# A change to a kernel

A Trainium2 kernel in raw Bass. Each change is traced through the code before it is run; then its result is given, and at the end why.

## The inputs

The reference program's inputs, by name, type and shape:

~~~text
L0_attn_x: float32 [2, 512, 256]
L0_attn_Wq: float32 [2048, 256]
L0_attn_Wk: float32 [2048, 256]
L0_attn_Wv: float32 [2048, 256]
L0_attn_Wo: float32 [256, 2048]
L0_ffn_router_w: float32 [32, 256]
L0_ffn_gate_w: float32 [32, 96, 256]
L0_ffn_up_w: float32 [32, 96, 256]
L0_ffn_down_w: float32 [32, 256, 96]
L1_attn_w_norm: float32 [256]
L1_attn_W_in: float32 [256, 1024]
L1_attn_conv_w: float32 [4, 512]
L1_attn_conv_b: float32 [512]
L1_attn_W_xp: float32 [512, 160]
L1_attn_W_dt: float32 [128, 512]
L1_attn_b_dt: float32 [512]
L1_attn_A_log: float32 [512, 16]
L1_attn_D: float32 [512]
L1_attn_W_out: float32 [512, 256]
L1_ffn_gate_cp: float32 [2033]
L1_ffn_up_cp: float32 [2033]
L1_ffn_down_cp: float32 [2033]
L2_attn_nu_log: float32 [32]
L2_attn_theta_log: float32 [32]
L2_attn_B_re: float32 [32, 256]
L2_attn_B_im: float32 [32, 256]
L2_attn_C_re: float32 [256, 32]
L2_attn_C_im: float32 [256, 32]
L2_attn_D: float32 [256]
L2_ffn_lut: float32 [16]
L2_ffn_gate_idx: int32 [688, 256]
L2_ffn_up_idx: int32 [688, 256]
L2_ffn_down_idx: int32 [256, 688]
L3_attn_w_q: float32 [256, 2048]
L3_attn_b_q: float32 [2048]
L3_attn_w_k: float32 [256, 2048]
L3_attn_b_k: float32 [2048]
L3_attn_w_v: float32 [256, 2048]
L3_attn_b_v: float32 [2048]
L3_attn_w_o: float32 [2048, 256]
L3_attn_b_o: float32 [256]
L3_ffn_router_scale: float32 [256]
L3_ffn_gate_w: float32 [256, 8]
L3_ffn_gate_up: float32 [8, 256, 512]
L3_ffn_down: float32 [8, 256, 256]
L3_ffn_per_expert_scale: float32 [8]
~~~

## The kernel

This version passes the check below. Parts that the changes do not touch are left out, as marked.

~~~python
from contextlib import ExitStack
import numpy as np
import concourse.bass as bass
from concourse import mybir
FP32 = mybir.dt.float32
FP32R = mybir.dt.float32r
BF16 = mybir.dt.bfloat16
INT32 = mybir.dt.int32
ACT = mybir.ActivationFunctionType
ALU = mybir.AluOpType
AXIS = mybir.AxisListType
P = 128
BATCH, T, D = 2, 512, 256
# ... lines 14 to 18 left out
QK_SCALE = float(HD) ** -0.5
# ... lines 20 to 22 left out
GROUPS = 8
F0 = E0 * I0 // GROUPS
F3 = E3 * I3 // GROUPS
CH, NS, RANK, TAPS = 512, 16, 128, 4
KC = CH // P
# ... lines 28 to 40 left out
        self.sem = ctx.enter_context(nc.semaphore(name))
        self.base = 0
    def at(self, n):
        return self.base + n
# ... lines 45 to 54 left out
    def all(self, instruction):
        self.link(instruction)
        self.wait()
class Machine:
    def __init__(self, nc, ctx, dram):
        self.nc, self.ctx, self.dram = nc, ctx, dram
        self.signals = {}
        sb = lambda name, shape, dt=FP32: ctx.enter_context(nc.sbuf_tensor(name, shape, dt))
# ... lines 63 to 83 left out
        self.banks = ctx.enter_context(nc.psum_tensor("banks", [P, 6, 512], FP32))
    def hold_parts(self, stage_ctx):
        sb = self.local(stage_ctx)
        self.xnT_parts_of[1] = [sb(f"xnT_{part}1", [P, KD, T], FP32R) for part in ("high", "low")]
    def hold_projection(self, stage_ctx):
        sb = self.local(stage_ctx)
# ... lines 90 to 96 left out
    def sig(self, name):
        if name not in self.signals:
            self.signals[name] = Signal(self.nc, self.ctx, name)
        return self.signals[name]
# ... lines 101 to 150 left out
def transition(m, ctx):
    nc, dram = m.nc, m.dram
    sb = m.local(ctx)
# ... lines 154 to 172 left out
    def scalar(act):
        act.wait_ge(loaded.sem, loaded.at(16 * len(constants)))
        chain = Chain(act, act_chain)
# ... lines 176 to 183 left out
        nc.scalar.activation(lru[:, 7:8], lru[:, 6:7], ACT.Exp, scale=-1.0).then_inc(lru_act.sem, 1)
# ... lines 185 to 191 left out
        chain = Chain(dve, lru_chain)
# ... lines 193 to 220 left out
def powers(m, ctx):
    nc, lru = m.nc, m.lru
    sb = m.local(ctx)
# ... lines 224 to 226 left out
    def gpsimd(pool):
        chain = Chain(pool, lru_chain)
        multiply = lambda out, a, b: nc.gpsimd.tensor_tensor(out, a, b, ALU.mult)
# ... lines 230 to 252 left out
        sb = m.local(ctx)
        self.m = m
        self.rows = sb("spline_rows", [P, 8, 3, D])
        self.loaded, self.chain = m.sig("points_loaded"), m.sig("pool_chain")
# ... lines 257 to 269 left out
        chain = Chain(pool, self.chain)
# ... lines 271 to 294 left out
class RowsBeside:
    def __init__(self, spline, bank):
        self.m, self.rows, self.bank = spline.m, spline.rows, bank
        self.turned, self.stored = self.m.sig("rows_turned"), self.m.sig("turned_stored")
    def tensor(self, pe, n, half):
        nc, m = self.m.nc, self.m
        if n or half:
            pe.wait_ge(self.stored.sem, self.stored.at(2 * n + half))
# ... lines 303 to 308 left out
    def scalar(self, act, n, half):
# ... lines 310 to 312 left out
        if half:
            src = m.banks[:, self.bank, 0:2 * P].rearrange("p (k c) -> p k c", k=KD)
            nc.scalar.activation(m.spline_down[:, 2 * q:2 * q + 2, side * P:(side + 1) * P], src, ACT.Copy)\
              .then_inc(self.stored.sem, 1)
# ... lines 317 to 322 left out
        last.then_inc(self.stored.sem, 1)
# ... lines 324 to 326 left out
class TableWeights:
    LINKS = 4 + 4 + 4
    def __init__(self, m, sb, first, lent=None):
        self.m, self.at = m, first
# ... lines 331 to 339 left out
        self.loaded, self.chain = m.sig("table_loaded"), m.sig("table_chain")
# ... lines 341 to 345 left out
    def start(self, sp):
        sp.dma_start(self.table[:], self.m.dram["lut"].broadcast_to([P, LUT])).then_inc(self.loaded.sem, 16)
# ... lines 348 to 351 left out
    def part(self, dve, g, par, pair, quarter):
        nc, chain = self.m.nc, Chain(dve, self.chain, self.LINKS * g)
        carry = lambda n: nc.vector.memset(self.carrier[:, n:n + 1], 0.0)
        chain.n = (0, 4, 4, 8)[quarter]
# ... lines 356 to 360 left out
        if quarter == 1:
            chain.wait()
            dve.sem_inc(self.read.sem, 1)
            dve.sem_inc(self.bits_ready.sem, 1)
# ... lines 365 to 404 left out
class Norm:
    def __init__(self, m, b, layer, banks, xn_free=None):
        self.m, self.b, self.layer, self.banks, self.xn_free = m, b, layer, banks, xn_free
        self.x, self.xnT, self.parts, self.rms = m.x_of[b], m.xnT_of[b], m.xnT_parts_of[b], m.rms_of[b]
        self.split = layer != 1
# ... lines 410 to 417 left out
        self.chain = None
    def stats(self, dve):
        m, nc = self.m, self.m.nc
        self.chain = chain = Chain(dve, self.ln_chain)
# ... lines 422 to 443 left out
    def scale(self, dve):
        m, nc, chain = self.m, self.m.nc, self.chain
# ... lines 446 to 467 left out
    def store(self, act, k):
        nc, bank = self.m.nc, self.m.banks[:, self.banks[k], :]
# ... lines 470 to 479 left out
    def add_input(self, pool):
        pool.wait_ge(self.normed.sem, self.normed.at(NT))
        self.m.nc.gpsimd.tensor_tensor(self.x[:], self.x[:], self.m.xn[:], ALU.add).then_inc(self.added.sem, 1)
# ... lines 483 to 570 left out
        sb = self.sb = m.local(ctx)
# ... lines 572 to 592 left out
def attention(m, layer, ctx, spline=None, ahead=None, buffers=None, norm_here=False):
# ... lines 594 to 612 left out
    sb, QK, VALUES = buffers.sb, buffers.QK, buffers.VALUES
# ... lines 614 to 633 left out
        b, at = SCORE_AT[i]
# ... lines 635 to 637 left out
    def turned_tile(k, of=None):
# ... lines 639 to 643 left out
    def high_qk(act, par, use):
        act.wait_ge(loaded[par].sem, loaded[par].at(16 * use))
        nc.scalar.activation(parts[par][0][:, 0:QK], raw[par][:, 0:QK], ACT.Copy).then_inc(qk_split_high.sem, 1)
    def high_values(act, par, use):
        act.wait_ge(values_loaded[par].sem, values_loaded[par].at(16 * use))
        nc.scalar.activation(values_parts[par][0][:], raw_values[par][:], ACT.Copy).then_inc(values_high.sem, 1)
# ... lines 650 to 676 left out
    def first_scalar(act):
        high_qk(act, 0, 1)
        high_values(act, 0, 1)
        nc.scalar.activation(parts[0][0][:, QK:], raw[0][:, QK:], ACT.Copy).then_inc(wo_high.sem, 1)
# ... lines 681 to 701 left out
    def tensor(pe):
# ... lines 703 to 801 left out
        pe.sem_inc(added.sem, 1)
# ... lines 803 to 828 left out
    def vector(dve):
# ... lines 830 to 845 left out
        def turn_rest(h, chain):
# ... lines 847 to 851 left out
            nc.vector.tensor_tensor(qkT[0:64], rot[:], qk_psum[0:64], ALU.add).then_inc(qk_ready.sem, 1)
# ... lines 853 to 858 left out
        def softmax(h, chain, next_turned=False):
# ... lines 860 to 925 left out
    def scalar(act):
        def spread_rest(h):
            if rotary:
                act.wait_ge(qk_projected.sem, qk_projected.at(2 * h + 2))
                nc.scalar.activation(qkT[64:P], qk_psum[64:P], ACT.Copy).then_inc(qk_rest_ready.sem, 1)
# ... lines 931 to 935 left out
        def store_v(n, half, par):
            act.wait_ge(v_projected.sem, v_projected.at(n + 1))
            out = v[par][:, 2 * half:2 * half + 2].rearrange("p t c -> p (t c)")
            nc.scalar.activation(out, v_psum, ACT.Copy).then_inc(v_ready.sem, 1)
        def exponentials(h):
            act.wait_ge(max_ready.sem, max_ready.at(h + 1))
            for i in (3, 2, 1, 0):
                last = nc.scalar.activation(prob_tile(i), score_tile(i), ACT.Exp, bias=neg_max[:, i:i + 1],
                                            scale=QK_SCALE, accum_out=row_sum[:, i:i + 1])
# ... lines 945 to 950 left out
        def store_y(h):
            act.wait_ge(attended.sem, attended.at(h + 1))
            if rotary:
                nc.scalar.activation(yT[:], v_psum, ACT.Copy, scale=1.0 / 3.0).then_inc(y_ready.sem, 1)
            else:
                nc.scalar.activation(yT[:], v_psum, ACT.Identity, bias=bias_of(h, 2)).then_inc(y_ready.sem, 1)
        def high_wo(h, par):
            act.wait_ge(added.sem, added.at(h))
            nc.scalar.activation(parts[par][0][:, QK:], raw[par][:, QK:], ACT.Copy).then_inc(wo_high.sem, 1)
# ... lines 960 to 1037 left out
        self.multiply, self.turn, self.add, self.activate = multiply, turn, add, activate
        self.store_turned, self.store_low, self.gate, self.close = store_turned, store_low, gate, close
        self.act_out, self.hidden = act_out, hidden
def gated_mlp_engines(m, shape, sb, first_bank, gate_up, down, scale_of, split, turned_banks=2, lent=None):
    nc = m.nc
    gate_done, gated, hidden_ready = m.sig("gate_up_done"), m.sig("gated"), m.sig("hidden_ready")
    hidden_turned, hiddenT_ready, added = m.sig("hidden_turned"), m.sig("hiddenT_ready"), m.sig("group_added")
    F, R = shape.cols, len(shape.rows)
    if lent is None:
        act_out = [sb(f"act_out{i}", [P, F])[:] for i in range(2)]
        hidden = [sb(f"hidden{i}", [P, F])[:] for i in range(2)]
        hiddenT = [sb(f"hiddenT{i}", [P, R, P], FP32R if split else FP32)[:] for i in range(2)]
        hiddenT_low = [sb(f"hiddenT_low{i}", [P, R, P], FP32R)[:] for i in range(2)] if split else None
    else:
        act_out, hidden, hiddenT, hiddenT_low = lent
# ... lines 1053 to 1062 left out
    def multiply(t, par, gpar):
        gate, up, both = gate_up_psum(par)
        if split:
            outs = [both] if both is not None else [gate, up]
            for w, out in enumerate(outs):
                for k in range(KD):
                    left = [part[:, k, t * P:(t + 1) * P] for part in m.xnT_parts]
                    right = [part if both is not None else part[:, w] for part in gate_up(gpar, k)]
                    last = exact_product(nc, out, left, right, k == 0, k == KD - 1)
            last.then_inc(gate_done.sem, 1)
            return
        if both is not None:
            for k in range(KD):
                last = nc.tensor.matmul(both, m.xnT[:, k, t * P:(t + 1) * P], gate_up(gpar, k),
                                        start=k == 0, stop=k == KD - 1)
        else:
            for w, out in enumerate((gate, up)):
                for k in range(KD):
                    last = nc.tensor.matmul(out, m.xnT[:, k, t * P:(t + 1) * P], gate_up(gpar, k)[:, w],
                                            start=k == 0, stop=k == KD - 1)
        last.then_inc(gate_done.sem, 1)
    def turn(pe, n, par, bank=None):
        bank = par if bank is None else bank
        pe.wait_ge(hidden_ready.sem, hidden_ready.at(n + 1))
# ... lines 1087 to 1092 left out
    def add(pe, n, t, par, gpar):
        pe.wait_ge(hiddenT_ready.sem, hiddenT_ready.at(n + 1))
        if split:
            pe.wait_ge(low_ready.sem, low_ready.at(n + 1))
            for r, rows in enumerate(shape.rows):
                left = [hiddenT[par][0:rows, r], hiddenT_low[par][0:rows, r]]
                last = exact_product(nc, m.acc_tile(t), left, [part[0:rows] for part in down(gpar, r)],
                                     False, False, skip_group_check=True)
            last.then_inc(added.sem, 1)
            return
        for r, rows in enumerate(shape.rows):
            last = nc.tensor.matmul(m.acc_tile(t), hiddenT[par][0:rows, r], down(gpar, r)[0:rows],
                                    start=False, stop=False, skip_group_check=True)
        last.then_inc(added.sem, 1)
    def activate(act, n, par):
        act.wait_ge(gate_done.sem, gate_done.at(n + 1))
        nc.scalar.activation(act_out[par], gate_up_psum(par)[0], shape.act).then_inc(gated.sem, 1)
    def store_turned(act, n, par, bank=None):
        bank = par if bank is None else bank
# ... lines 1112 to 1125 left out
    def gate(dve, n, g, t, par):
# ... lines 1127 to 1136 left out
        last.then_inc(hidden_ready.sem, 1)
# ... lines 1138 to 1148 left out
def mixture(m, layer, ctx, table_at=None, buffers=None, rows=None, norm=None):
# ... lines 1150 to 1152 left out
    F, R = shape.cols, len(shape.rows)
# ... lines 1154 to 1160 left out
    ITEMS = NT * GROUPS
# ... lines 1162 to 1166 left out
    sb = m.local(ctx)
# ... lines 1168 to 1184 left out
    multiply, turn, add = mlp.multiply, mlp.turn, mlp.add
# ... lines 1186 to 1194 left out
    def load_router(sp):
        sp.dma_start(router[:], router_dram).then_inc(loaded.sem, 16)
        if layer == 3:
            sp.dma_start(router_scale[:], m.dram["router_scale"]).then_inc(loaded.sem, 16)
            sp.dma_start(per_expert[:], m.dram["per_expert"].broadcast_to([P, E])).then_inc(loaded.sem, 16)
# ... lines 1200 to 1229 left out
    def tensor(pe):
        pe.sem_inc(added.sem, 1)
# ... lines 1232 to 1266 left out
        chain = Chain(dve, dve_chain)
# ... lines 1268 to 1276 left out
        chain = chains[0]
# ... lines 1278 to 1295 left out
    def vector(dve):
# ... lines 1297 to 1299 left out
        chain = chains[0]
# ... lines 1301 to 1330 left out
        for n in range(ITEMS - TAIL, ITEMS):
# ... lines 1332 to 1335 left out
    def high_gu(act, g, gpar, use):
        act.wait_ge(experts_loaded[gpar].sem, experts_loaded[gpar].at(use))
        nc.scalar.activation(parts[gpar][0][:, 0:GU], raw[gpar][:, 0:GU], ACT.Copy)\
          .then_inc(gu_high.sem, 1)
    def high_down(act, g, gpar):
        if not (isinstance(g, int) and g < 2):
            act.wait_ge(added.sem, added.at(NT * (g - 1) + 1))
        nc.scalar.activation(parts[gpar][0][:, GU:], raw[gpar][:, GU:], ACT.Copy)\
# ... lines 1344 to 1349 left out
    def scalar(act):
        def step_act(n, c, pair, final=False):
            if not (final and n == ITEMS - 1):
# ... lines 1353 to 1380 left out
        for n in range(ITEMS - TAIL, ITEMS):
            step_act(n, n % UNROLL, n // UNROLL, final=n >= ITEMS - UNROLL)
        if norm:
            norm.scalar(act, norm.phases - 1)
    def gpsimd(pool):
        def low(columns, high, split, g, gpar):
            pool.wait_ge(high.sem, high.at(g + 1))
            nc.gpsimd.tensor_tensor(parts[gpar][1][:, columns], raw[gpar][:, columns],
                                    parts[gpar][0][:, columns].bitcast(FP32), ALU.subtract)\
              .then_inc(split.sem, 1)
# ... lines 1391 to 1422 left out
    return Stage(close, sync, tensor, vector, scalar, gpsimd), ahead, (added, ITEMS + 1)
def state_space(m, b, ctx, norm, load_in):
# ... lines 1425 to 1431 left out
    dt_done, dt_taken, softplus_step, logged = (m.sig("dt_done"), m.sig("dt_taken"), m.sig("softplus_step"),
                                                m.sig("softplus_logged"))
# ... lines 1434 to 1439 stand in the diff
                                             m.sig("z_gated"))
    y_taken, gated_y, joined = m.sig("y_taken"), m.sig("gated_y"), m.sig("joined")
    multiplied, bent, hidden_ready = m.sig("gate_up_done"), m.sig("gated"), m.sig("hidden_ready")
    dve_chain = m.sig("dve_chain")
    DECAYS, INFLOWS, PRODUCTS = 2, 4, 3
# ... lines 1445 to 1465 stand in the diff
        NORM_VECTOR[48] = norm.scale_again
# ... lines 1467 to 1473 left out
    sb = m.local(ctx)
    u, silu_z = sb("u", [P, KC, T]), sb("silu_z", [P, KC, T])
    delta, du = sb("delta", [P, KC, T]), sb("du", [P, KC, T])
    Bs, Cs = sb("Bs", [P, NS, T]), sb("Cs", [P, NS, T])
    rings = sb("rings", [P, INFLOWS + PRODUCTS, T])
    inflow, product = rings[:, 0:INFLOWS], rings[:, INFLOWS:]
    state = sb("state", [P, 3, T])
# ... lines 1481 to 1502 stand in the diff
        sp.dma_start(w_xp, dram["w_xp"]).then_inc(xp_loaded.sem, 16)
# ... lines 1504 to 1506 left out
    def tensor(pe):
        def project(out, column, done):
            for k in range(KD):
                last = nc.tensor.matmul(out, m.w_in[:, k, column * P:(column + 1) * P], m.xmT[k],
                                        start=k == 0, stop=k == KD - 1)
# ... lines 1512 to 1541 stand in the diff
                for k in range(KD):
                    last = nc.tensor.matmul(out, m.spline_gu[:, k, w, f * P:(f + 1) * P], m.xnT[:, k, half],
                                            start=k == 0, stop=k == KD - 1)
            last.then_inc(multiplied.sem, 1)
        def add(i):
            pe.wait_ge(hidden_ready.sem, hidden_ready.at(i + 1))
            for t in range(2):
                nc.tensor.matmul(m.acc_tile(i % 2 * 2 + t), hidden[i % 2][:, t * P:(t + 1) * P],
                                 m.spline_down[:, i // 2], start=False, stop=False, skip_group_check=True)
        def join(c):
            if c == 0:
                pe.wait_ge(out_loaded.sem, out_loaded.at(16))
            pe.wait_ge(gated_y.sem, gated_y.at(c + 1))
            for t in range(NT):
# ... lines 1556 to 1561 stand in the diff
            project(x_psum(c), c, x_projected)
        clear_acc(m, pe)
        pe.wait_ge(xp_loaded.sem, xp_loaded.at(16))
        for k in range(KC):
            pe.wait_ge(u_ready.sem, u_ready.at(k + 1))
            last = to_bc(k)
            if k == KC - 1:
# ... lines 1569 to 1571 left out
        pe.wait_ge(loaded.sem, loaded.at(16 * len(loads)))
        pe.wait_ge(dt_in.sem, dt_in.at(1))
# ... lines 1574 to 1587 stand in the diff
                pe.wait_ge(y_taken.sem, y_taken.at(c - 1))
# ... lines 1589 to 1606 stand in the diff
                pe.wait_ge(z_taken.sem, z_taken.at(KC))
# ... lines 1608 to 1613 stand in the diff
        def take_x(c):
            act.wait_ge(x_projected.sem, x_projected.at(c + 1))
            nc.scalar.activation(conv[:, c], x_psum(c), ACT.Identity, scale=vec[:, c, TAPS - 1:TAPS],
                                 bias=vec[:, c, 4:5]).then_inc(first_tap.sem, 1)
# ... lines 1618 to 1624 stand in the diff
        def relu_dt(c):
            nc.scalar.activation(delta[:, c], dt_psum(c), ACT.Relu, bias=vec[:, c, 5:6]).then_inc(dt_taken.sem, 1)
        def exp_dt(c, step):
            act.wait_ge(softplus_step.sem, softplus_step.at(step))
            nc.scalar.activation(du[:, c], du[:, c], ACT.Exp, scale=-1.0).then_inc(softplus_step.sem, 1)
        def ln_dt(c, step):
            act.wait_ge(softplus_step.sem, softplus_step.at(step))
            nc.scalar.activation(du[:, c], du[:, c], ACT.Ln, bias=1.0).then_inc(logged.sem, 1)
# ... lines 1633 to 1641 left out
        nc.scalar.preload_act_table_set("natural_log_exp_and_others")
        act.wait_ge(loaded.sem, loaded.at(16 * len(loads)))
# ... lines 1644 to 1654 stand in the diff
                act.wait_ge(delta_ready.sem, delta_ready.at(c + 1))
            act.wait_ge(scanned.sem, scanned.at(step + 1))
            if step == 1:
                act.wait_ge(dt_taken.sem, dt_taken.at(1))
            nc.scalar.activation(decay_psum(step), delta[:, c], ACT.Exp, scale=A[:, c, n:n + 1])\
              .then_inc(decay_ready.sem, 1)
# ... lines 1661 to 1671 stand in the diff
                relu_dt(RELU_AT[step])
            if step in EXP_AT:
                exp_dt(EXP_AT[step], 6)
            if step in LN_AT:
                ln_dt(LN_AT[step], 5 + LN_AT[step])
            if step == TABLE_AT:
                nc.scalar.preload_act_table_set("exp_and_others")
            if step in Z_BEND:
                z = Z_BEND[step]
                act.wait_ge(z_projected.sem, z_projected.at(z + 1))
                if z < 2:
                    nc.scalar.activation(silu_z[:, z], z_psum, ACT.Tanh, scale=0.5).then_inc(z_bent.sem, 1)
                else:
                    nc.scalar.activation(silu_z[:, z], z_psum, ACT.Copy).then_inc(z_taken.sem, 1)
# ... lines 1686 to 1691 left out
        for c in (2, 3):
            act.wait_ge(z_taken.sem, z_taken.at(KC))
            nc.scalar.activation(silu_z[:, c], silu_z[:, c], ACT.Silu).then_inc(z_gated.sem, 1)
    def vector(dve):
        chain = Chain(dve, dve_chain)
        dve.wait_ge(vec_loaded.sem, vec_loaded.at(16))
        for c in range(KC):
            dve.wait_ge(first_tap.sem, first_tap.at(c + 1))
            for j in range(TAPS - 2, -1, -1):
                back = TAPS - 1 - j
                last = nc.vector.scalar_tensor_tensor(conv[:, c, back:], x_psum(c)[:, 0:T - back], vec[:, c, j:j + 1],
                                                      conv[:, c, back:], ALU.mult, ALU.add)
# ... lines 1704 to 1706 left out
        dve.wait_ge(a_ready.sem, a_ready.at(1))
        chain.link(nc.vector.tensor_scalar(A[:], A[:], -1.0, None, ALU.mult))
        dve.wait_ge(bc_done.sem, bc_done.at(1))
        chain.all(nc.vector.tensor_copy(split[0:2 * NS], bc_psum))
        chain.all(nc.vector.tensor_tensor(rest, bc_psum, split[0:2 * NS], ALU.subtract))
        chain.all(nc.vector.tensor_copy(mid, rest))
        chain.link(nc.vector.tensor_copy(split[2 * NS:4 * NS], mid))
        nc.vector.tensor_tensor(split[4 * NS:6 * NS], rest, mid, ALU.subtract).then_inc(bc_split.sem, 1)
# ... lines 1715 to 1739 stand in the diff
            nc.vector.tensor_tensor_scan(state[:, step % 3], decay_psum(step), inflow[:, step % INFLOWS],
                                         0.0, ALU.mult, ALU.add).then_inc(scanned.sem, 1)
        def take_y(c):
            dve.wait_ge(summed.sem, summed.at(2 * NS * (c // 2 + 1) - 1 + c % 2 + PRODUCTS))
            nc.vector.scalar_tensor_tensor(u[:, c], u[:, c], vec[:, c, 6:7], y_psum(c), ALU.mult, ALU.add)\
              .then_inc(y_taken.sem, 1)
        def gate_z(c):
            dve.wait_ge(z_bent.sem, z_bent.at(c + 1))
            nc.vector.scalar_tensor_tensor(silu_z[:, c], silu_z[:, c], 1.0, z_psum, ALU.add, ALU.mult)\
# ... lines 1749 to 1759 left out
        for step in range(STEPS):
            c, n = channel_of(step), state_of(step)
            if step + 1 < STEPS:
                scan(step + 1)
# ... lines 1764 to 1780 stand in the diff
                gate_y(Y_GATE[step])
            if step in NORM_VECTOR:
# ... lines 1783 to 1785 left out
        for c in (2, 3):
            take_y(c)
# ... lines 1788 to 1806 stand in the diff
                pool.wait_ge(dt_taken.sem, dt_taken.at(2))
                nc.gpsimd.tensor_tensor(delta[:, late], delta[:, late], du[:, late], ALU.add)\
                  .then_inc(delta_ready.sem, 1)
            if step in DELTA_TIMES:
                late = DELTA_TIMES[step]
                pool.wait_ge(delta_ready.sem, delta_ready.at(late + 1))
                nc.gpsimd.tensor_tensor(du[:, late], delta[:, late], u[:, late], ALU.mult)\
# ... lines 1814 to 1819 stand in the diff
            in_loaded.close(16)
# ... lines 1821 to 1828 stand in the diff
                     (hidden_ready, ITEMS)):
            s.close(n)
    return Stage(close, sync, tensor, vector, scalar, gpsimd), (joined, KC)
def clear_acc(m, pe):
    for h in range(2):
        m.nc.tensor.matmul(m.acc[:, h, :], m.ident_bf[0:1], m.mask_bf[0:1, 0:1].broadcast_to([1, T]), start=True,
                           stop=False, skip_group_check=True)
def linear_recurrence(m, b, ctx, parts, norm, split_here):
# ... lines 1837 to 1839 left out
    ITEMS = 2 * NT
    N2 = 2 * STATES
    STEPS = 9
    sb = m.local(ctx)
# ... lines 1844 to 1855 left out
    multiply, turn, add = mlp.multiply, mlp.turn, mlp.add
    activate, store_turned, gate = mlp.activate, mlp.store_turned, mlp.gate
    store_low = mlp.store_low
    lru_psum = m.banks[0:N2, 4 + 1, :]
    NORM_AT = {0: (0,), 1: (1,), 4: (2,), 5: (3, 4), 6: (5,), 7: (6, 7)}
    norm_phases = lambda n: NORM_AT.get(n, ())
    def sync(sp):
        sp.dma_start(w_b[:], dram["lru_b"]).then_inc(loaded.sem, 16)
        sp.dma_start(w_c[:], dram["lru_c"]).then_inc(loaded.sem, 16)
        sp.dma_start(skip[:], dram["lru_d"].broadcast_to([P, D])).then_inc(skip_loaded.sem, 16)
    def tensor(pe):
# ... lines 1867 to 1879 left out
        multiply(0, 0, 0)
        for n in range(ITEMS):
            if n < NT:
                double(2 * n + 1)
            if n + 1 < ITEMS:
                if n + 1 == NT and split_here:
                    pe.wait_ge(piece_split.sem, piece_split.at(3))
                multiply((n + 1) % NT, (n + 1) % 2, (n + 1) // NT)
# ... lines 1888 to 1892 left out
            if n:
                add(pe, n - 1, (n - 1) % NT, (n - 1) % 2, (n - 1) // NT)
            for phase in norm_phases(n):
                norm.tensor(pe, phase)
        pe.wait_ge(h_ready.sem, h_ready.at(STEPS + 1))
# ... lines 1898 to 1900 left out
        add(pe, ITEMS - 1, NT - 1, 1, 1)
    def vector(dve):
# ... lines 1903 to 1906 left out
        def double(s):
# ... lines 1908 to 1910 left out
            nc.vector.tensor_tensor(h[:, shift:], h[:, shift:], lru_psum[:, shift:], ALU.add)\
# ... lines 1912 to 1914 left out
        for n in range(ITEMS):
# ... lines 1916 to 1918 left out
            if n + 1 < ITEMS:
# ... lines 1920 to 1923 left out
    def scalar(act):
        def high(piece):
            at = slice(*pieces[piece])
            nc.scalar.activation(parts[0][:, at], m.lut_w[:, at], ACT.Copy).then_inc(piece_high.sem, 1)
# ... lines 1928 to 1938 left out
    def gpsimd(pool):
# ... lines 1940 to 1948 left out
        nc.gpsimd.tensor_tensor(m.x_of[b][:], m.x_of[b][:], extra[:], ALU.add).then_inc(skip_step.sem, 1)
# ... lines 1950 to 1961 left out
def join(m, b, done, also=None, out=None):
    nc, x = m.nc, m.x_of[b]
    joined, stored = m.sig("sequence_joined"), m.sig("sequence_stored")
    def vector(dve):
# ... lines 1966 to 1968 left out
        for h in range(2):
            x_pair = x[:, 2 * h:2 * h + 2].rearrange("p t d -> p (t d)")
            nc.vector.tensor_tensor(x_pair, x_pair, m.acc[:, h, :], ALU.add).then_inc(joined.sem, 1)
    def sync(sp):
        for h in range(2):
            sp.wait_ge(joined.sem, joined.at(h + 1))
            sp.dma_start(out[b, h * 2 * P:(h + 1) * 2 * P].rearrange("(t p) d -> p t d", p=P),
                         x[:, 2 * h:2 * h + 2]).then_inc(stored.sem, 16)
    return Stage(lambda: joined.close(2), sync=sync if out is not None else None, vector=vector)
def wait_stored(m):
    stored = m.sig("sequence_stored")
    def sync(sp):
        sp.wait_ge(stored.sem, stored.at(BATCH * 32))
# ... lines 1982 to 1994 left out
def hybrid_stack_kernel(nc, dram, out):
    with ExitStack() as ctx:
        m = Machine(nc, ctx, dram)
        with ExitStack() as projection_ctx:
# ... lines 1999 to 2016 left out
            for b in range(BATCH):
                with ExitStack() as layer_ctx:
                    m.turn_to(b)
                    z_projected = m.sig("ss_z_projected")
                    norm = Norm(m, 1 - b, 1 + b, (2, 2), (z_projected.sem, z_projected.at(KC)))
# ... lines 2022 to 2040 left out
def shape_constants():
# ... lines 2042 to 2050 left out
    rows = np.arange(6 * NS)[:, None] % (2 * NS) == np.arange(2 * NS)[None, :]
    out["ones"] = np.ones((1, P), f32)
    out["select"] = rows.astype(bf16)
# ... lines 2054 to 2057 left out
    base, frac, at = spline_grid()
# ... lines 2059 to 2074 left out
    at = i - 1 - base[:, None]
# ... lines 2076 to 2080 left out
def by_rows(w, rows=P):
    return np.ascontiguousarray(w.reshape(-1, rows, w.shape[-1]).transpose(1, 0, 2))
def laid_out(v):
# ... lines 2084 to 2106 left out
    out["router0"] = by_rows(v["L0_ffn_router_w"].T)
# ... lines 2108 to 2110 left out
    out["router3"] = by_rows(v["L3_ffn_gate_w"])
    out["experts3"] = experts(gate_up(gu[:, :, 0].reshape(D, -1), gu[:, :, 1].reshape(D, -1)),
                              down(v["L3_ffn_down"].reshape(E3 * I3, D)))
    out["router_scale"] = np.ascontiguousarray(v["L3_ffn_router_scale"].reshape(KD, P).T)
# ... lines 2115 to 2121 stand in the diff
                          v["L1_attn_D"][None]])
    out["ss_vec"] = np.ascontiguousarray(vec.reshape(7, KC, P).transpose(2, 1, 0))
    out["a_log"] = by_rows(v["L1_attn_A_log"])
# ... lines 2125 to 2129 left out
    out["lru_b"] = by_rows(np.concatenate([v["L2_attn_B_re"], v["L2_attn_B_im"]]).T)
# ... lines 2131 to 2141 left out
def kernel(**inputs):
    import concourse.bacc as bacc
    from concourse.bass_utils import run_bass_kernel_spmd
    arrays = laid_out({name: np.asarray(a) for name, a in inputs.items()})
    arrays.update(shape_constants())
    arrays = {f"in_{name}": np.ascontiguousarray(a) for name, a in arrays.items()}
    nc = bacc.Bacc("TRN2", target_bir_lowering=False, num_devices=1)
    dram = {name[3:]: nc.dram_tensor(name, a.shape, mybir.dt.from_np(a.dtype), kind="ExternalInput").ap()
            for name, a in arrays.items()}
# ... lines 2151 to 2154 left out
~~~

## The check

Each version is built for the chip and then run in the instruction-level simulator with its race detector on. The run must end, and the outputs must be finite and agree with the reference within bounds. A version can fail by a data race, a semaphore race, a deadlock, NaN or inf, wrong values, a read of memory that it has not written, or a refusal by the build. The simulator fills memory that was never written with NaN and refuses most reads of bytes that still belong to an earlier tile.

## Change 1, to the kernel above

~~~diff
--- before.py
+++ after.py
@@ -1434,6 +1434,7 @@
     a_ready, delta_ready, du_ready = m.sig("a_ready"), m.sig("delta_ready"), m.sig("du_ready")
     first_spread, first_stored = m.sig("first_spread"), m.sig("first_stored")
     spread, stored = m.sig("bc_spread"), m.sig("bc_stored")
+    own_inflow, half_taken, up_taken = m.sig("own_inflow"), m.sig("half_gate_taken"), m.sig("up_taken")
     inflow_ready, decay_ready, scanned = m.sig("inflow_ready"), m.sig("decay_ready"), m.sig("scanned")
     product_ready, summed = m.sig("product_ready"), m.sig("summed")
     z_projected, z_bent, z_taken, z_gated = (m.sig("ss_z_projected"), m.sig("z_bent"), m.sig("z_taken"),
@@ -1445,21 +1446,26 @@
     STEPS = KC * NS
     channel_of = lambda step: 2 * (step // (2 * NS)) + step % 2
     state_of = lambda step: step // 2 % NS
-    SPREADS, FIRST, LEAD = 2 * NS, 3, 6
+    ROWS = [("B", 0), ("B", 1)] + [row for n in range(NS - 2) for row in (("C", n), ("B", n + 2))] + \
+           [("C", NS - 2), ("C", NS - 1)]
+    NROWS = len(ROWS)
+    place = {row: r for r, row in enumerate(ROWS)}
+    LEAD = 4
     HALF = T // 2
     ITEMS = INTER1 // P * 2
-    GATE_AT = {7 + i * 54 // (ITEMS - 1): i for i in range(ITEMS)}
-    ADD_AT = {step + 1: i for step, i in GATE_AT.items()}
+    GATE_AT = {9 + i * 52 // (ITEMS - 1): i for i in range(ITEMS)}
+    ADD_AT = {step + 3: i for step, i in GATE_AT.items()}
     TANH_AT = {step + 2: i for step, i in GATE_AT.items()}
-    MULTIPLY_FIRST = 3
-    ABS_AT, RELU_AT = {0: 3, 2: 2}, {0: 3, 3: 2}
-    EXP_AT, LN_AT, TABLE_AT = {4: 2, 5: 3}, {6: 2, 7: 3}, 8
-    DELTA_ADD, DELTA_TIMES = {10: 2, 18: 3}, {14: 2, 22: 3}
+    FINISH_AT = {step + 5: i for step, i in GATE_AT.items()}
+    MULTIPLY_FIRST = 4
+    ABS_AT, RELU_AT = {0: 3, 4: 2}, {0: 3, 5: 2}
+    EXP_AT, LN_AT, TABLE_AT = {6: 2, 7: 3}, {8: 2, 9: 3}, 10
+    DELTA_ADD, DELTA_TIMES = {12: 2, 20: 3}, {16: 2, 24: 3}
     Z_AT = {28: 0, 31: 1, 35: 2, 38: 3}
     Z_BEND = {31: 0, 34: 1, 38: 2, 41: 3}
     Z_GATE = {30: 0, 33: 1}
     Y_GATE = {35: 0, 36: 1}
-    JOIN_AT = {37: 0, 41: 1}
+    JOIN_AT = {40: 0, 42: 1}
     NORM_VECTOR = {37: norm.stats, 42: norm.scale}
     NORM_ROOT = 40
     if norm.with_xm:
@@ -1481,22 +1487,22 @@
     w_out = sb("w_out", [P, KC, D])
     vec, A = sb("vec", [P, KC, 7]), sb("A", [P, KC, NS])
     select, split = sb("select", [6 * NS, 2 * NS], BF16), sb("bc_parts", [6 * NS, T], BF16)
-    act_out, hidden = sb("act_out", [P, HALF]), [sb(f"hidden{i}", [P, HALF]) for i in range(2)]
+    hidden, half_gate = [sb(f"hidden{i}", [P, HALF]) for i in range(2)], sb("half_gate", [P, HALF])
     rank_in, w_dt = Bs[:, NS - 2], Bs[:, NS - 1]
     w_xp = product.rearrange("p a t -> p (a t)")[:, 0:KC * (RANK + 2 * NS)].rearrange("p (k c) -> p k c", k=KC)
     rest, mid = state[0:2 * NS, 1], state[0:2 * NS, 2].bitcast(BF16)[:, 0:T]
     conv = delta
     bank = lambda i: m.banks[:, i, :]
     x_psum = lambda c: bank((4, 5, 2, 3)[c])
-    rank_psum, bc_psum = bank(0), m.banks[0:2 * NS, 1, :]
+    rank_psum, wide_psum, bc_psum = bank(0), bank(1), m.banks[0:2 * NS, 1, :]
     dt_psum = lambda c: bank((4, 5, 0, 3)[c])
-    first_psum = lambda j: bank(2 - j % 2)
     decay_psum = lambda step: bank(1 + 2 * (step % DECAYS))
     y_psum = lambda c: bank(4 + c % 2)
     gate_psum, up_psum = m.banks[:, 0, 0:HALF], m.banks[:, 0, HALF:]
-    spread_psum, z_psum = bank(2), bank(2)
-    row_of = lambda j: (j % 2) * NS + j // 2
-    home_of = lambda j: (Cs if j % 2 else Bs)[:, j // 2]
+    z_psum = bank(2)
+    row_of = lambda r: (NS if ROWS[r][0] == "C" else 0) + ROWS[r][1]
+    home_of = lambda r: (Cs if ROWS[r][0] == "C" else Bs)[:, ROWS[r][1]]
+    row_psum = lambda r: bank(1 if r == 1 else 2)
     loads = [(w_dt, dram["w_dt"]), (A[:], dram["a_log"]), (select[:], dram["select"])]
     def sync(sp):
         sp.dma_start(vec[:], dram["ss_vec"]).then_inc(vec_loaded.sem, 16)
@@ -1512,30 +1518,25 @@
             last.then_inc(done.sem, 1)
         def project_z(c):
             if c == 0:
-                pe.wait_ge(stored.sem, stored.at(SPREADS - FIRST))
+                pe.wait_ge(stored.sem, stored.at(NROWS - 1))
             else:
                 pe.wait_ge(z_taken.sem, z_taken.at(c))
             project(z_psum, KC + c, z_projected)
         def to_rank(k):
-            return nc.tensor.matmul(rank_psum, w_xp[:, k, 0:RANK], u[:, k], start=k == 0, stop=k == KC - 1)
+            return nc.tensor.matmul(rank_psum, w_xp[:, k, 2 * NS:], u[:, k], start=k == 0, stop=k == KC - 1)
         def to_bc(k):
-            return nc.tensor.matmul(bc_psum, w_xp[:, k, RANK:], u[:, k], start=k == 0, stop=k == KC - 1)
+            return nc.tensor.matmul(wide_psum, w_xp[:, k, 0:P], u[:, k], start=k == 0, stop=k == KC - 1)
         def to_dt(c):
             nc.tensor.matmul(dt_psum(c), w_dt[:, c * P:(c + 1) * P], rank_in, start=True, stop=True)\
               .then_inc(dt_done.sem, 1)
-        def spread_row(j, out):
-            r = row_of(j)
-            return nc.tensor.matmul(out, select[:, r:r + 1].broadcast_to([6 * NS, P]), split[:], start=True, stop=True)
-        def spread_first(j):
-            if j >= 2:
-                pe.wait_ge(first_stored.sem, first_stored.at(j - 1))
-            spread_row(j, first_psum(j)).then_inc(first_spread.sem, 1)
-        def spread_next(j):
-            if j == FIRST:
-                pe.wait_ge(first_stored.sem, first_stored.at(FIRST))
-            else:
-                pe.wait_ge(stored.sem, stored.at(j - FIRST))
-            spread_row(j, spread_psum).then_inc(spread.sem, 1)
+        def spread_row(r):
+            if r == 2:
+                pe.wait_ge(first_stored.sem, first_stored.at(1))
+            elif r > 2:
+                pe.wait_ge(stored.sem, stored.at(r - 1))
+            of = row_of(r)
+            nc.tensor.matmul(row_psum(r), select[:, of:of + 1].broadcast_to([6 * NS, P]), split[:],
+                             start=True, stop=True).then_inc((first_spread if r == 0 else spread).sem, 1)
         def multiply(i):
             f, half = i // 2, slice(i % 2 * HALF, (i % 2 + 1) * HALF)
             for w, out in enumerate((gate_psum, up_psum)):
@@ -1556,6 +1557,7 @@
                 last = nc.tensor.matmul(m.acc_tile(t), u[:, c, t * P:(t + 1) * P], w_out[:, c],
                                         start=False, stop=False, skip_group_check=True)
             last.then_inc(joined.sem, 1)
+        pe.sem_inc(summed.sem, PRODUCTS)
         if load_in:
             pe.wait_ge(in_loaded.sem, in_loaded.at(16))
         for c in range(KC):
@@ -1574,14 +1576,12 @@
         to_dt(0)
         to_dt(1)
         pe.wait_ge(bc_split.sem, bc_split.at(1))
-        spread_first(0)
-        spread_first(1)
+        spread_row(0)
+        spread_row(1)
         to_dt(2)
         to_dt(3)
-        spread_first(2)
-        for j in range(FIRST, LEAD):
-            spread_next(j)
-        pe.sem_inc(summed.sem, PRODUCTS)
+        for r in range(2, LEAD + 1):
+            spread_row(r)
         for step in range(STEPS):
             c, n = channel_of(step), state_of(step)
             if c >= 2 and n == 0:
@@ -1589,18 +1589,19 @@
             pe.wait_ge(product_ready.sem, product_ready.at(step + 1))
             nc.tensor.matmul(y_psum(c), m.ident[:], product[:, step % PRODUCTS], start=n == 0, stop=n == NS - 1)\
               .then_inc(summed.sem, 1)
-            if step + LEAD < SPREADS:
-                spread_next(step + LEAD)
+            if step + LEAD + 1 < NROWS:
+                spread_row(step + LEAD + 1)
             if step in JOIN_AT:
                 join(JOIN_AT[step])
             if step == MULTIPLY_FIRST:
                 pe.wait_ge(dt_taken.sem, dt_taken.at(2))
                 multiply(0)
+            if GATE_AT.get(step, ITEMS) + 1 < ITEMS:
+                item = GATE_AT[step] + 1
+                pe.wait_ge(up_taken.sem, up_taken.at(item))
+                multiply(item)
             if step in ADD_AT:
-                item = ADD_AT[step]
-                add(item)
-                if item + 1 < ITEMS:
-                    multiply(item + 1)
+                add(ADD_AT[step])
             if step in Z_AT:
                 project_z(Z_AT[step])
             if step in NORM_TURN:
@@ -1608,6 +1609,7 @@
                 norm.turn(pe, NORM_TURN[step])
             if step in XM_TURN:
                 norm.turn_again(pe, XM_TURN[step])
+        add(ITEMS - 1)
         join(2)
         join(3)
     def scalar(act):
@@ -1618,7 +1620,6 @@
         def silu_u(c):
             act.wait_ge(conv_ready.sem, conv_ready.at(c + 1))
             nc.scalar.activation(u[:, c], conv[:, c], ACT.Silu).then_inc(u_ready.sem, 1)
-        steps = [0]
         def abs_dt(c):
             act.wait_ge(dt_done.sem, dt_done.at(c + 1))
             nc.scalar.activation(du[:, c], dt_psum(c), ACT.Abs, bias=vec[:, c, 5:6]).then_inc(softplus_step.sem, 1)
@@ -1644,11 +1645,15 @@
         nc.scalar.activation(A[:], A[:], ACT.Exp).then_inc(a_ready.sem, 1)
         act.wait_ge(low_rank.sem, low_rank.at(1))
         nc.scalar.activation(rank_in, rank_psum, ACT.Copy).then_inc(dt_in.sem, 1)
+        def store_row(r):
+            act.wait_ge(spread.sem, spread.at(r))
+            nc.scalar.activation(home_of(r), row_psum(r), ACT.Copy).then_inc(stored.sem, 1)
         for c in range(2):
             abs_dt(c)
             exp_dt(c, 2 * c + 1)
             ln_dt(c, 2 * c + 2)
-        act.wait_ge(first_stored.sem, first_stored.at(2))
+        store_row(1)
+        act.wait_ge(stored.sem, stored.at(1))
         for step in range(STEPS):
             c, n = channel_of(step), state_of(step)
             if n == 0:
@@ -1661,11 +1666,12 @@
             if step in TANH_AT:
                 item = TANH_AT[step]
                 act.wait_ge(multiplied.sem, multiplied.at(item + 1))
-                nc.scalar.activation(act_out[:], gate_psum, ACT.Tanh, scale=0.5).then_inc(bent.sem, 1)
-            j = step + LEAD - 4
-            if FIRST <= j < SPREADS:
-                act.wait_ge(spread.sem, spread.at(j - FIRST + 1))
-                nc.scalar.activation(home_of(j), spread_psum, ACT.Copy).then_inc(stored.sem, 1)
+                if item:
+                    act.wait_ge(hidden_ready.sem, hidden_ready.at(item))
+                nc.scalar.activation(half_gate[:], gate_psum, ACT.Copy, scale=0.5).then_inc(half_taken.sem, 1)
+                nc.scalar.activation(hidden[item % 2][:], gate_psum, ACT.Tanh, scale=0.5).then_inc(bent.sem, 1)
+            if 1 <= step < NROWS - 1:
+                store_row(step + 1)
             if step in ABS_AT:
                 abs_dt(ABS_AT[step])
             if step in RELU_AT:
@@ -1715,25 +1721,27 @@
         def relu_dt(c):
             dve.wait_ge(softplus_step.sem, softplus_step.at(2 * c + 1))
             chain.link(nc.vector.tensor_scalar(delta[:, c], dt_psum(c), vec[:, c, 5:6], 0.0, ALU.add, ALU.max))
-        def store_first(j):
-            dve.wait_ge(first_spread.sem, first_spread.at(j + 1))
-            nc.vector.tensor_copy(home_of(j), first_psum(j)).then_inc(first_stored.sem, 1)
         def finish_delta(c):
             dve.wait_ge(logged.sem, logged.at(c + 1))
             chain.wait()
             nc.vector.tensor_tensor(delta[:, c], delta[:, c], du[:, c], ALU.add).then_inc(delta_ready.sem, 1)
             dve.wait_ge(delta_ready.sem, delta_ready.at(c + 1))
             nc.vector.tensor_tensor(du[:, c], delta[:, c], u[:, c], ALU.mult).then_inc(du_ready.sem, 1)
-        store_first(0)
+        dve.sem_inc(scanned.sem, DECAYS)
         relu_dt(0)
+        dve.wait_ge(first_spread.sem, first_spread.at(1))
+        nc.vector.tensor_copy(home_of(0), row_psum(0)).then_inc(first_stored.sem, 1)
         finish_delta(0)
-        store_first(1)
         relu_dt(1)
         finish_delta(1)
-        store_first(2)
-        dve.sem_inc(scanned.sem, DECAYS)
+        dve.wait_ge(first_stored.sem, first_stored.at(1))
+        dve.wait_ge(du_ready.sem, du_ready.at(2))
+        nc.vector.tensor_tensor(inflow[:, 1], du[:, 1], Bs[:, 0], ALU.mult).then_inc(own_inflow.sem, 1)
         def scan(step):
-            dve.wait_ge(inflow_ready.sem, inflow_ready.at(step + 1))
+            if step == 1:
+                dve.wait_ge(own_inflow.sem, own_inflow.at(1))
+            else:
+                dve.wait_ge(inflow_ready.sem, inflow_ready.at(max(step, 1)))
             dve.wait_ge(decay_ready.sem, decay_ready.at(step + 1))
             if step >= 3:
                 dve.wait_ge(product_ready.sem, product_ready.at(step - 2))
@@ -1764,17 +1772,16 @@
             if c >= 2 and n == 0:
                 take_y(c - 2)
             dve.wait_ge(scanned.sem, scanned.at(step + 1 + DECAYS))
-            if 2 * n + 1 >= FIRST and step < SPREADS and step % 2 == 0:
-                dve.wait_ge(stored.sem, stored.at(2 * n + 2 - FIRST))
+            if step < 2 * NS and step % 2 == 0:
+                dve.wait_ge(stored.sem, stored.at(place["C", n]))
             dve.wait_ge(summed.sem, summed.at(step + 1))
             nc.vector.tensor_tensor(product[:, step % PRODUCTS], state[:, step % 3], Cs[:, n], ALU.mult)\
               .then_inc(product_ready.sem, 1)
             if step in GATE_AT:
                 item = GATE_AT[step]
                 dve.wait_ge(bent.sem, bent.at(item + 1))
-                chain.all(nc.vector.scalar_tensor_tensor(act_out[:], act_out[:], 1.0, up_psum, ALU.add, ALU.mult))
-                nc.vector.scalar_tensor_tensor(hidden[item % 2][:], act_out[:], 0.5, gate_psum, ALU.mult, ALU.mult)\
-                  .then_inc(hidden_ready.sem, 1)
+                bend = hidden[item % 2][:]
+                nc.vector.scalar_tensor_tensor(bend, bend, 1.0, up_psum, ALU.add, ALU.mult).then_inc(up_taken.sem, 1)
             if step in Z_GATE:
                 gate_z(Z_GATE[step])
             if step in Y_GATE:
@@ -1788,19 +1795,29 @@
             gate_y(c)
         dve_chain.close(chain.n)
     def gpsimd(pool):
+        def finish(i):
+            pool.wait_ge(half_taken.sem, half_taken.at(i + 1))
+            pool.wait_ge(up_taken.sem, up_taken.at(i + 1))
+            bend = hidden[i % 2][:]
+            nc.gpsimd.tensor_tensor(bend, bend, half_gate[:], ALU.mult).then_inc(hidden_ready.sem, 1)
         for step in range(STEPS):
             c, n = channel_of(step), state_of(step)
+            if step == 1:
+                continue
             if n == 0:
                 pool.wait_ge(du_ready.sem, du_ready.at(c + 1))
-            if step < SPREADS and step % 2 == 0:
-                if 2 * n < FIRST:
-                    pool.wait_ge(first_stored.sem, first_stored.at(2 * n + 1))
-                else:
-                    pool.wait_ge(stored.sem, stored.at(2 * n + 1 - FIRST))
+            if step == 0:
+                pool.wait_ge(first_stored.sem, first_stored.at(1))
+            elif step < 2 * NS and step % 2 == 0:
+                pool.wait_ge(stored.sem, stored.at(place["B", n]))
+            if step == 3:
+                pool.wait_ge(du_ready.sem, du_ready.at(2))
             if step >= INFLOWS:
                 pool.wait_ge(scanned.sem, scanned.at(step + 1 - INFLOWS + DECAYS))
             nc.gpsimd.tensor_tensor(inflow[:, step % INFLOWS], du[:, c], Bs[:, n], ALU.mult)\
               .then_inc(inflow_ready.sem, 1)
+            if step in FINISH_AT:
+                finish(FINISH_AT[step])
             if step in DELTA_ADD:
                 late = DELTA_ADD[step]
                 pool.wait_ge(logged.sem, logged.at(late + 1))
@@ -1814,6 +1831,7 @@
                   .then_inc(du_ready.sem, 1)
             if step == NORM_ADD:
                 norm.add_input(pool)
+        finish(ITEMS - 1)
     def close():
         norm.close()
         if load_in:
@@ -1821,8 +1839,9 @@
         for s, n in ((vec_loaded, 16), (xp_loaded, 16), (loaded, 16 * len(loads)), (out_loaded, 16),
                      (x_projected, KC), (first_tap, KC), (conv_ready, KC), (u_ready, KC), (low_rank, 1), (dt_in, 1),
                      (bc_done, 1), (bc_split, 1), (dt_done, KC), (dt_taken, 2), (softplus_step, 8), (logged, KC),
-                     (a_ready, 1), (delta_ready, KC), (du_ready, KC), (first_spread, FIRST), (first_stored, FIRST),
-                     (spread, SPREADS - FIRST), (stored, SPREADS - FIRST), (inflow_ready, STEPS),
+                     (a_ready, 1), (delta_ready, KC), (du_ready, KC), (first_spread, 1), (first_stored, 1),
+                     (spread, NROWS - 1), (stored, NROWS - 1), (inflow_ready, STEPS - 1), (own_inflow, 1),
+                     (half_taken, ITEMS), (up_taken, ITEMS),
                      (decay_ready, STEPS), (scanned, STEPS + DECAYS), (product_ready, STEPS),
                      (summed, STEPS + PRODUCTS), (z_projected, KC), (z_bent, 2), (z_taken, KC), (z_gated, 2),
                      (y_taken, KC), (gated_y, KC), (joined, KC), (multiplied, ITEMS), (bent, ITEMS),
@@ -2115,7 +2134,7 @@
     out["per_expert"] = v["L3_ffn_per_expert_scale"].reshape(1, E3)
     out["w_norm"] = np.ascontiguousarray(v["L1_attn_w_norm"].reshape(KD, P).T)
     out["w_in"] = by_rows(v["L1_attn_W_in"])
-    out["w_xp"] = by_rows(v["L1_attn_W_xp"])
+    out["w_xp"] = by_rows(np.roll(v["L1_attn_W_xp"], 2 * NS, axis=1))
     out["w_dt"] = v["L1_attn_W_dt"]
     out["w_out"] = by_rows(v["L1_attn_W_out"])
     vec = np.concatenate([v["L1_attn_conv_w"], v["L1_attn_conv_b"][None], v["L1_attn_b_dt"][None],
~~~

### Trace

1. Hunks in order.
 - Names: three new semaphores, `own_inflow`, `half_taken`, `up_taken`.
 - Schedule: `ROWS` replaces the alternating B/C index, with `LEAD = 4`. GATE/ADD/TANH/FINISH and softplus steps shift; JOIN moves to 40 and 42.
 - Buffers: `act_out` goes and `half_gate` comes (same size). `wide_psum` is bank 1; `row_psum` is bank 2, or bank 1 for row 1.
 - PE: `to_rank`/`to_bc` take rolled columns; `spread_row`; `summed` is pre-incremented at the start; `multiply(i+1)` moves to the GATE step ahead of `add`; a trailing `add(ITEMS - 1)`.
 - ACT: `store_row`; TANH writes `half_gate` and `hidden`.
 - DVE: copies row 0, makes inflow 1, does the first half of the gate.
 - Pool: skips step 1, gains `finish`.
 - Close counts, and `np.roll` on the host.

2. Rolled weights. 160 columns [rank 128, B 16, C 16] rolled by 32 give [B, C, rank]. `w_xp[:, k, 2 * NS:]` is the 128 rank columns. `w_xp[:, k, 0:P]` gives B and C on partitions 0–31 of bank 1, plus unused products. `bc_psum` reads only 0–31. Values stay right, and 128×512 fp32 fits a bank.

3. Row numbering. NROWS = 2 + 28 + 2 = 32. B,n sits at 2n−1 for n ≥ 1; C,n at 2n+2 for n ≤ 14; C,15 at 31. Row r ≥ 1 is the r-th increment of both `spread` and `stored`. ACT stores row 1 before its loop and rows 2..31 at steps 1..30. Waits: Pool step 2 needs stored 1 (B,1), Pool step 30 stored 29 (B,15); DVE step 0 needs 2 (C,0), step 30 needs 31 (C,15). All agree; the closes are NROWS−1 = 31.

4. Banks of rows. Is bank 1 free for row 1? PE waits `bc_split`, after DVE's reads of `bc_psum`. ACT reads row 1 and waits `stored.at(1)` before decay 0 writes bank 1. Row 2 reuses bank 2 after `first_stored.at(1)`; row r > 2 after `stored.at(r - 1)`. Decay 1 in bank 3 waits `dt_taken.at(1)`, from `relu_dt(3)` in ACT step 0. `w_dt` in Bs[:, 15] is overwritten only by row 29, long after `to_dt(3)`. Closed.

5. Can the row pipeline stall? PE step s waits stored s+4, made in ACT step s+3, whose decay needs scans through s+1. DVE issues scan s+1 in step s before product s. At s = 4: row 9 needs stored 8, ACT step 7, scan 5, decay 5, all available. `multiply(0)` then needs dt_taken 2 from ACT step 5. At s = 26: row 31 needs stored 30 from ACT step 29. Early `sem_inc(summed, 3)` lets products 0 and 1 through while PE is still in rows 3 and 4. No cycle.

6. Early increments. In the second sequence, could `sem_inc(summed)` overtake a count of the first? PE ends with `join(3)`, which waits `gated_y`, behind the last `take_y` with its wait on the full `summed`. `scanned` is likewise fully waited by DVE's last product. Closed.

7. Inflow 1. DVE writes `inflow[:, 1]` from du[:, 1] and Bs[:, 0] after waits on `du_ready.at(2)` and `first_stored.at(1)`. scan(1) waits `own_inflow`; scan(2) waits inflow_ready 2, which is Pool steps 0 and 2. The total is 63 = STEPS−1. Pool step 5 reuses slot 1 after scanned.at(4), meaning scans 0 and 1. Pool step 3 waits du_ready 2. Closed.

8. Softplus counts. abs/exp for channels 0 and 1 give 4; abs 3 gives 5, abs 2 gives 6; both late exps wait 6 and give 7 and 8; logs wait 7 and 8. Pool's delta add at 12 needs logged 3 from ACT step 8. Fine.

9. Item timing. INTER1's definition is left out. `spline_rows` is `[P, 8, 3, D]`, and the turning code fills `spline_down[:, 2 * q:2 * q + 2, side * P:...]` per n. Eight 128×256 blocks of each of three matrices suggest INTER1 = 1024, so ITEMS = 16; this is an inference. Then GATE steps 9 + i·52//15 are 9, 12, 15, 19, 22, 26, 29, 33, 36, 40, 43, 47, 50, 54, 57, 61. The finish of item 14 falls at 62 and item 15 is handled after the loop, so none is lost.

10. Gate bank 0. PE at GATE step of i waits `up_taken.at(i + 1)`, then overwrites bank 0. DVE waited `bent`, whose Tanh follows the `half_gate` copy on ACT, a strict FIFO engine per the Trainium skill's PSUM page. So both ACT reads and DVE's read are finished. `half_gate` is rewritten for item i after `hidden_ready.at(item)`, meaning Pool's finish(i−1). Closed.

11. Gate deadlock? PE step 12 waits up_taken 2, from DVE step 12, bent 2 from ACT step 14, hidden_ready 1 from Pool step 14. Pool 14 needs scans through 10 and stored 13 (ACT step 12). None needs PE past step 12. The add at PE 12 needs hidden_ready 1 as well. No cycle.

12. Reuse of `hidden[item % 2]`. Tanh(2), ACT step 17, now writes `hidden[0]`, which PE's `add(0)` reads. What orders them? Tanh waits `multiplied.at(3)` and `hidden_ready.at(2)`. With the steps of 9, `multiply(2)` is issued in PE step 12 by `if GATE_AT.get(step, ITEMS) + 1 < ITEMS`, and `add(0)` also falls in PE step 12 (9+3), by `if step in ADD_AT`, which stands after it. So `multiplied` reaching 3 comes before `add(0)`, and does not cover it.

13. Other routes for that pair. hidden_ready 2 comes from finish(1), behind up_taken 2 and half_taken 2: DVE and ACT only. Decay 17 needs scans through 15; scan 15 in DVE step 14 follows product 13, whose `summed.at(14)` covers y matmuls through 10, while add(0) is in PE step 12. ACT step 16 stored row 17, spread in PE step 12 ahead of multiply and add. None covers `add(0)`. In time the add normally finishes early, but nothing makes it so.

14. Where the gap is 4 or more, `add(i−2)` lies in an earlier PE step than `multiply(i)`, and matmuls complete in program order by the Trainium skill's TensorE page, so `multiplied` covers it. With ITEMS = 8 the gaps are 7 or 8 and the question would close.
 The replaced code was safe at any gap: its PE ran `add(item)` before `multiply(item + 1)`.

15. Remaining. Pool's `finish` uses SBUF only, legal for that engine. `project_z(0)` waits stored 31 before taking bank 2. Joins at 40 and 42 follow Y_GATE 35 and 36. Added semaphores are all closed with their totals.

16. Weighing. Rows, banks, counts and deadlocks close. The one open place is ACT's Tanh into `hidden[item % 2]` against PE's read in `add(item - 2)`: where two GATE steps are 3 apart, as 16 items give, `multiplied` does not cover the read, and for items 0 and 2 no other wait does. It would be met first as an unordered write after read at items 0 and 2. The doubt is the inferred ITEMS; with 14 or fewer the version would pass. The forecast is a data race on `hidden`.

Verdict before the run: it fails with a data race (chance of passing: 33 in 100).

### Result

The version failed with a data race.

~~~text
RaceCondition: Single-core race (core 0)
WRITE(hidden0_10) without proper synchronization with prior op READ(hidden0_10) which is PE instruction #3558, but this WRITE is only synchronized with PE instructions through #3557.
Prior Instruction I-7152 :  PE Matmult wait:S[hidden_ready]>=65 out=[dt.float32@acc_set:[[1024, 128], [1, 256]]] in=[dt.float32@spline_down_set:[[2048, 128], [1, 256]], dt.float32@hidden0_10_set:[[256, 128], [1, 128]]] start_tensor_calc=False stop_tensor_calc=False tile_size=(128, 128) tile_position=(0, 0) 
Current Instruction I-8221 : ACT Activation out=[dt.float32@hidden0_10_set:[[256, 128], [1, 256]]] in=[dt.float32@banks_set:[[3072, 128], [1, 256]], 0, 0.5, 0] func=ActivationFunctionType.Tanh  update:S[gated]++1
~~~

## Trying a fix

Steps 12 and 14 found this fault. PE instruction #3558 is the first matmul of `add(0)`, reading `hidden0_10`. The Tanh I-8221 writes it knowing PE only through #3557, the end of `multiply(2)`. Placing the add first puts its read under the `multiplied` count that Tanh already awaits.

~~~diff
--- before.py
+++ after.py
@@ -1597,10 +1597,10 @@
                 pe.wait_ge(dt_taken.sem, dt_taken.at(2))
                 multiply(0)
+            if step in ADD_AT:
+                add(ADD_AT[step])
             if GATE_AT.get(step, ITEMS) + 1 < ITEMS:
                 item = GATE_AT[step] + 1
                 pe.wait_ge(up_taken.sem, up_taken.at(item))
                 multiply(item)
-            if step in ADD_AT:
-                add(ADD_AT[step])
             if step in Z_AT:
                 project_z(Z_AT[step])
~~~

Gate steps are likely at least 3 apart, so `add(i - 2)` now always precedes `multiply(i)`, and `multiplied.at(i + 1)` covers both of its matmuls. No count or space changes. `multiply(2)` now stands behind `hidden_ready` 1, but its `up_taken` 2 already depended on that through Tanh(1), so no new cycle appears. The remaining risk is a second fault that the race hid, in left-out lines or in the moved schedule. Chance of passing: 85 in 100.

The patched version passed the check.

The run confirms that the race is gone and that no second fault stood behind it in the check; the patched version was not run on a chip. The patch cures the fault: it only reorders PE, and keeps the early `multiply`. Where both fall in one step, `multiply` now queues behind `add`. That `hidden[0]` here means items 0 and 2 rests on an unprinted semaphore base and the inferred 16 items.

## Why change 1 failed

The Trainium skill's TensorE page says that matmuls complete in program order, so `multiplied` covers a read of `hidden` only if `add(i - 2)` is issued before `multiply(i)`. Before the change, PE ran `add(item)` ahead of `multiply(item + 1)`, and Tanh wrote `act_out`, which PE never read. On a chip nothing orders the pair either, so a late matmul could read overwritten bytes; this was not run on a chip.

The trace in hindsight. The forecast was right. Step 12 decided it, with step 13 excluding other routes. Step 9 rested on left-out lines: ITEMS = 16 was inferred from block shapes; the race supports gaps of 3, without printing the count. One remark goes further than the runs show: step 16 says "with 14 or fewer the version would pass". With 14 items the steps are 9 + i·52//13 = 9 + 4i, gap 4, so this race would close; no run had that count. The result settles the open doubt whether anything unseen ordered Tanh after `add`: nothing did. The patched version passed with only the two blocks swapped, which bears out the order named in steps 12 and 14.

To carry over. When a buffer's reader and the instruction whose semaphore frees that buffer sit on one queue that completes in order, and a change swaps them or moves the writer into that buffer, check for each schedule gap that the increment is issued after the last read, or that another wait of the writer covers that read.
